# Residual adds gathered on GpSimd under one semaphore, control rows spread over four PE quadrants, and channel-max and statistics work moved earlier

A Trainium2 kernel in raw Bass, reviewed for correctness before it was run.

## The reference

~~~python
import numpy as np
import jax
import jax.numpy as jnp
def _softmax(x, axis=-1):
    return jax.nn.softmax(x, axis=axis)
def _gelu(x):
    return jax.nn.gelu(x, approximate=True)
def _silu(x):
    return jax.nn.silu(x)
def _sigmoid(x):
    return jax.nn.sigmoid(x)
def _layernorm(x, axis=-1, eps=1e-5):
    m = jnp.mean(x, axis=axis, keepdims=True)
    v = jnp.var(x, axis=axis, keepdims=True)
    return (x - m) / jnp.sqrt(v + eps)
def _scatter_add(tgt, idx, src, axis=0):
    return tgt.at[idx].add(src)
def _segment_sum(src, seg, n):
    return jax.ops.segment_sum(src, seg, n)
kernel_name = 'mk_conv_preact_d1_conv_nchw512_abde29'
def setup_inputs(seed: int = 0):
    np.random.seed(seed)
    _w = jnp.asarray
    def _rec_inputs():
        import jax
        import jax.numpy as jnp
        _gk = jax.random.key(seed)
        x = -8.268e-05 + 0.9999 * jax.random.normal(jax.random.fold_in(_gk, 1), (32, 512, 56, 56), jnp.float32)
        return x
    x = _rec_inputs()
    def _L0_conv_setup():
        import jax, jax.numpy as jnp
        import numpy as np
        B, C, H, W = (32, 512, 56, 56)
        key = jax.random.key(seed)
        k1, k2, k3 = jax.random.split(key, 3)
        x = jax.random.normal(k1, (B, C, H, W), dtype=jnp.float32)
        scale = 1.0 / np.sqrt(C)
        W1 = jax.random.normal(k2, (C, C), dtype=jnp.float32) * scale
        W3 = jax.random.normal(k3, (C, C), dtype=jnp.float32) * scale
        return {'x': x, 'W1': W1, 'W3': W3}
    _L0_conv_all = _L0_conv_setup()
    _L0_conv_in = {k: v for k, v in _L0_conv_all.items() if k in ('W1', 'W3', )}
    del _L0_conv_all
    return {
        "x": x,
        "L0_conv_W1": _L0_conv_in["W1"],
        "L0_conv_W3": _L0_conv_in["W3"],
    }
def reference(x, L0_conv_W1, L0_conv_W3):
    import jax
    import jax.numpy as jnp
    def _L0_conv_ref(x, W1, W3):
        import jax, jax.numpy as jnp
        import numpy as np
        B, C, H, W = (32, 512, 56, 56)
        x = jax.nn.relu(x)
        avg_region = jnp.mean(x, axis=(2, 3), keepdims=True)
        peak_region = jnp.max(x, axis=(2, 3), keepdims=True)
        x = jnp.where(peak_region - avg_region < 0.5, 0.0, x)
        cmax = jnp.max(x, axis=1, keepdims=True)
        cmean = jnp.mean(x, axis=1, keepdims=True)
        bb = 1.0 - jnp.exp(-jnp.abs(cmax - cmean))
        x = bb * x
        x_max = jnp.max(x, axis=(2, 3), keepdims=True)
        pooled = jnp.mean(x, axis=(2, 3))
        control1 = jax.nn.sigmoid(pooled @ W1.T)[:, :, None, None]
        control3 = jax.nn.relu(pooled @ W3.T)
        control3 = jnp.where(control3 < 1.0, 1.2, control3)[:, :, None, None]
        thres = control1 * control3 * x_max
        return jnp.where(x < thres, 0.0, x)
    def _gn(v, G=32, eps=1e-5):
        B_, C_, H_, W_ = v.shape
        g = v.reshape(B_, G, C_ // G, H_, W_)
        m = jnp.mean(g, axis=(2, 3, 4), keepdims=True)
        s = jnp.var(g, axis=(2, 3, 4), keepdims=True)
        return ((g - m) / jnp.sqrt(s + eps)).reshape(v.shape)
    def _ln_c(v, eps=1e-6):
        m = jnp.mean(v, axis=1, keepdims=True)
        s = jnp.var(v, axis=1, keepdims=True)
        return (v - m) / jnp.sqrt(s + eps)
    def _ln_t(v, eps=1e-5):
        m = jnp.mean(v, axis=-1, keepdims=True)
        s = jnp.var(v, axis=-1, keepdims=True)
        return (v - m) / jnp.sqrt(s + eps)
    def _to_tokens(v):
        B_, C_, H_, W_ = v.shape
        return v.reshape(B_, C_, H_ * W_).transpose(0, 2, 1)
    def _from_tokens(t, like):
        B_, C_, H_, W_ = like.shape
        return t.transpose(0, 2, 1).reshape(B_, C_, H_, W_)
    x = x + _L0_conv_ref(_gn(x), L0_conv_W1, L0_conv_W3)
    return x
_drawn_inputs = setup_inputs
def setup_inputs(seed=0):
    import zlib
    import numpy as np
    out = dict(_drawn_inputs(seed))
    spreads = {}
    factors = {'L0_conv_W3': 7.162}
    for name, (base, spread) in spreads.items():
        noise = np.random.default_rng([zlib.crc32(name.encode()), seed]).standard_normal(out[name].shape)
        drawn = base * np.exp(spread * noise) if base else spread * noise
        out[name] = jnp.asarray(drawn.astype(out[name].dtype))
    for name, factor in factors.items():
        out[name] = (out[name] * factor).astype(out[name].dtype)
    return out
~~~

## The kernel before

This version passed the check below.

~~~python
from contextlib import ExitStack
import concourse.bass as bass
from concourse import mybir
F32 = mybir.dt.float32
BF16 = mybir.dt.bfloat16
I32 = mybir.dt.int32
ALU = mybir.AluOpType
ACT = mybir.ActivationFunctionType
AX = mybir.AxisListType
P = 128
GROUPS = 32
GN_EPS = 1e-5
PEAK_MARGIN = 0.5
CONTROL_FLOOR = 1.0
CONTROL_DEFAULT = 1.2
CHUNK = 392
BLOCK = 98
SUBSET = 128
BN_CHUNK = 448
SHARED = 1
class Sample:
    def __init__(self, i, parity):
        self.i, self.parity = i, parity
    def count(self, per_sample, upto):
        return self.i * (2 * per_sample) + (self.parity * per_sample + upto)
    def slot_count(self, upto):
        return self.i * 16 + 16 * upto
    def next(self):
        return Sample(self.i, 1) if self.parity == 0 else Sample(self.i + 1, 0)
class Steps:
    def __init__(self, eng, sem, sample, per_sample):
        self.eng, self.sem, self.sample, self.per_sample = eng, sem, sample, per_sample
        self.done = 0
    def step(self, ins):
        self.done += 1
        ins.then_inc(self.sem, 1)
    def wait(self, back=0):
        self.eng.wait_ge(self.sem, self.sample.count(self.per_sample, self.done - back))
def gated_sparsifier(nc, x, w1, w3, out):
    B, C, H, W = x.shape
    HW = H * W
    T = C // P
    TA = T - SHARED
    Q = HW // CHUNK
    J = CHUNK // BLOCK
    NBLK = Q * J
    BANKS = Q // 4
    NG = 4
    GC = Q // NG
    GPIX = GC * CHUNK
    POOLED_GROUPS = [(g, g + 1) for g in range(NG)]
    NPOOL = len(POOLED_GROUPS)
    HALF = HW // 2
    NBN = HW // BN_CHUNK
    PER_GROUP = C // GROUPS
    assert T == 4 and Q == 8 and HW == Q * CHUNK and CHUNK == J * BLOCK and B % 2 == 0
    assert NBN * BN_CHUNK == HW
    x_tiles = x.rearrange("b (t p) h w -> b p t (h w)", p=P)
    out_tiles = out.rearrange("b (t p) h w -> b p t (h w)", p=P)
    with ExitStack() as ctx:
        def sb(name, shape, dt=F32):
            return ctx.enter_context(nc.sbuf_tensor(name, shape, dt))
        def ps(name, shape):
            return ctx.enter_context(nc.psum_tensor(name, shape, F32))
        def sem(name):
            return ctx.enter_context(nc.semaphore(name))
        xs = sb("xs", [P, 2, T, HW])
        rs = sb("rs", [P, SHARED + 2 * TA, HW])
        mx = sb("mx", [P, HW])
        wt = sb("wt", [P, 2, T, C])
        ident = sb("ident", [P, P])
        group_avg = sb("group_avg", [P, P])
        chan_avg = sb("chan_avg", [P, 32])
        ones = sb("ones", [P, 1])
        row_pick = sb("row_pick", [P, 4])
        part_pick = sb("part_pick", [P, 2])
        ident_bf = sb("ident_bf", [P, P], BF16)
        cmean_rows = sb("cmean_rows", [P, BANKS, CHUNK])
        control_sb = cmean_rows[0:64, :, :].rearrange("p b f -> p (b f)")[:, 0:C]
        half_neg = sb("half_neg", [P, T])
        bnst = sb("bnst", [P, 2, NBN, 6])
        bnag = sb("bnag", [P, 2, 2])
        bnsq = sb("bnsq", [P, 2])
        st = sb("st", [P, 2, T])
        gst = sb("gst", [P, 2, T])
        gsq = sb("gsq", [P, T])
        gvar = sb("gvar", [P, T])
        geps = sb("geps", [P, T])
        rstd = sb("rstd", [P, T])
        mrs = sb("mrs", [P, T])
        shift = sb("shift", [P, T])
        rsum = sb("rsum", [P, T])
        peak = sb("peak", [P, T])
        margin = sb("margin", [P, T])
        least = sb("least", [P, 1])
        fails = sb("fails", [P, 1])
        flag = sb("flag", [1, 1], I32)
        fpeak = sb("fpeak", [P, T])
        fmargin = sb("fmargin", [P, T])
        keep = sb("keep", [P, T])
        cmax = sb("cmax", [P, NBLK])
        diff = sb("diff", [P, NBLK])
        negdiff = sb("negdiff", [P, NBLK])
        expd = sb("expd", [P, NBLK])
        bb = sb("bb", [P, NBLK])
        bb_rest = sb("bb_rest", [P, NBLK])
        bb_parts = sb("bb_parts", [P, 3, NBLK], BF16)
        ymax_parts = sb("ymax_parts", [P, T, NG])
        ymax = sb("ymax", [P, T])
        pooled = sb("pooled", [P, T, NPOOL])
        logits = sb("logits", [P, 2 * T])
        exp_neg = sb("exp_neg", [P, T])
        den = sb("den", [P, T])
        control1 = sb("control1", [P, T])
        c3_high = sb("c3_high", [P, T])
        c3_low = sb("c3_low", [P, T])
        control3 = sb("control3", [P, T])
        control = sb("control", [P, T])
        thres = sb("thres", [P, T])
        ps_pix = ps("ps_pix", [P, 4, 512])
        ps_rows = ps("ps_rows", [P, BANKS, 512])
        ps_small = ps("ps_small", [P, 512])
        ps_group = ps("ps_group", [P, 512])
        ps_cols = ps_small[0:BLOCK, 0:NBLK]
        ps_control = ps_small[:, 64:64 + 2 * T].rearrange("p (m t) -> p m t", t=T)
        ps_count = ps_small[0:1, 128:129]
        def turn_banks(part):
            first = 2 * [0, 1, None, 0][part] if part != 2 else None
            return ps_rows[:, :, :] if part == 2 else ps_pix[:, first:first + 2, :]
        x_loaded = [[sem(f"x_loaded_{p}_{t}") for t in range(T)] for p in range(2)]
        x_stored = [[sem(f"x_stored_{p}_{t}") for t in range(T)] for p in range(2)]
        w_loaded = [sem("w1_loaded"), sem("w3_loaded")]
        settled = {e: sem(f"settled_{n}") for n, e in
                   (("pe", nc.tensor), ("dve", nc.vector), ("pool", nc.gpsimd), ("sp", nc.sync))}
        const_step = sem("const_step")
        const_step_pool = sem("const_step_pool")
        mrs_ready = sem("mrs_ready")
        consts_ready = sem("consts_ready")
        ones_ready = sem("ones_ready")
        w_turned = sem("w_turned")
        wt_ready = sem("wt_ready")
        act_step = sem("act_step")
        stats_act = sem("stats_act")
        stats_dve = sem("stats_dve")
        group_sums = sem("group_sums")
        group_copied = sem("group_copied")
        pool_step = sem("pool_step")
        affine_ready = sem("affine_ready")
        relu_done = sem("relu_done")
        fails_ready = sem("fails_ready")
        count_ready = sem("count_ready")
        flag_ready = sem("flag_ready")
        mask_step = sem("mask_step")
        r_final = sem("r_final")
        rows_tried = sem("rows_tried")
        rows_final = sem("rows_final")
        rows_copied = sem("rows_copied")
        cols_ready = sem("cols_ready")
        max_part = sem("max_part")
        turned = sem("turned")
        cmax_part = sem("cmax_part")
        negdiff_ready = sem("negdiff_ready")
        expd_ready = sem("expd_ready")
        bb_ready = sem("bb_ready")
        bb_rows = sem("bb_rows")
        gated = sem("gated")
        pooled_ready = sem("pooled_ready")
        control_rows = sem("control_rows")
        control_copied = sem("control_copied")
        control_ready = sem("control_ready")
        logits_ready = sem("logits_ready")
        exp_neg_ready = sem("exp_neg_ready")
        dve_step = sem("dve_step")
        kept = sem("kept")
        added_dve = sem("added_dve")
        added_pool = sem("added_pool")
        def slot(parity, t):
            return t if t < SHARED else SHARED + TA * parity + (t - SHARED)
        def r_tile(s, t):
            return rs[:, slot(s.parity, t), :]
        DVE_CREDIT = 1
        POOL_CREDIT = 2 * (T - 1)
        def wait_r_slot_free(eng, s, t):
            if t == 0:
                eng.wait_ge(added_dve, s.count(1, 1))
            else:
                eng.wait_ge(added_pool, s.count(T - 1, t))
        def wait_added(eng, s, t):
            if t == 0:
                eng.wait_ge(added_dve, s.count(1, 1 + DVE_CREDIT))
            else:
                eng.wait_ge(added_pool, s.count(T - 1, t + POOL_CREDIT))
        ADD_ORDER = [0, 1, 2, 3]
        STATS_DVE = [1, 2]
        STATS_ACT = [0, 3]
        RELU_ORDER = [1, 2, 3, 0]
        def wait_loaded(eng, s, t):
            eng.wait_ge(x_loaded[s.parity][t], s.slot_count(1))
        def each_sample(eng, body):
            with eng.Fori(0, B // 2 - 1) as i:
                for parity in range(2):
                    body(Sample(i, parity), True, True)
            for parity in range(2):
                body(Sample(B // 2 - 1, parity), parity == 0, False)
        def settle(eng):
            eng.sem_inc(settled[eng], 1)
        block = ctx.enter_context(nc.Block())
        @block.sync
        def _(sp):
            def load(s, t):
                sp.dma_start(xs[:, s.parity, t, :], x_tiles[bass.ds(s.i * 2 + s.parity, 1), :, t, :]
                             .rearrange("b p f -> (b p) f")).then_inc(x_loaded[s.parity][t], 16)
            def store(s, t):
                wait_added(sp, s, t)
                settle(sp)
                sp.dma_start(out_tiles[bass.ds(s.i * 2 + s.parity, 1), :, t, :]
                             .rearrange("b p f -> (b p) f"), xs[:, s.parity, t, :]
                             ).then_inc(x_stored[s.parity][t], 16)
            for t in range(T):
                load(Sample(0, 0), t)
            for m, w in enumerate((w1, w3)):
                sp.dma_start(rs[:, slot(1, SHARED + m), 0:T * C].rearrange("p (k c) -> p k c", k=T),
                             w.rearrange("(k p) c -> p k c", p=P)).then_inc(w_loaded[m], 16)
            for t in range(T):
                load(Sample(0, 1), t)
            def reload(s, t):
                sp.wait_ge(x_stored[s.parity][t], s.slot_count(1))
                settle(sp)
                load(Sample(s.i + 1, s.parity), t)
            def sample(s, _, has_second_next):
                for n, t in enumerate(ADD_ORDER):
                    store(s, t)
                    if has_second_next and n >= 1:
                        reload(s, ADD_ORDER[n - 1])
                if has_second_next:
                    reload(s, ADD_ORDER[-1])
            each_sample(sp, sample)
            for parity in range(2):
                for t in range(T):
                    sp.wait_ge(x_stored[parity][t], 16 * (B // 2))
        @block.tensor
        def _(pe):
            def channel_mean_tile(s, t, last_sem):
                for q in range(Q):
                    b, k = q // 4, q % 4
                    mm = pe.matmul(ps_rows[32 * k:32 * k + 32, b, 0:CHUNK], chan_avg[:, :],
                                   r_tile(s, t)[:, CHUNK * q:CHUNK * (q + 1)],
                                   start=(t == RELU_ORDER[0]), stop=(t == RELU_ORDER[-1]), skip_group_check=True,
                                   tile_position=(0, 32 * k))
                if last_sem is not None:
                    mm.then_inc(last_sem, 1)
            order = RELU_ORDER
            def group_stats(s):
                pe.wait_ge(stats_act, s.count(1, 1))
                pe.wait_ge(stats_dve, s.count(1, 1))
                pe.matmul(ps_group[:, 0:2 * T], group_avg[:, :], st[:, :, :].rearrange("p a t -> p (a t)"),
                          start=True, stop=True).then_inc(group_sums, 1)
            def channel_mean_first(s):
                for n, t in enumerate(order[:-1]):
                    pe.wait_ge(relu_done, s.count(T, n + 1))
                    channel_mean_tile(s, t, None)
            pe.wait_ge(consts_ready, 1)
            pe.wait_ge(ones_ready, 1)
            for m in range(2):
                pe.wait_ge(w_loaded[m], 16)
                for k in range(T):
                    n = T * m + k
                    if n >= 4:
                        pe.wait_ge(wt_ready, n - 3)
                    for c in range(T):
                        mm = pe.transpose(ps_pix[:, n % 4, P * c:P * (c + 1)],
                                          rs[:, slot(1, SHARED + m), C * c + P * k:C * c + P * (k + 1)],
                                          ident[:, :])
                    mm.then_inc(w_turned, 1)
            group_stats(Sample(0, 0))
            channel_mean_first(Sample(0, 0))
            def sample(s, has_next, _):
                pe.wait_ge(fails_ready, s.count(1, 1))
                pe.matmul(ps_count, fails[:, :], ones[:, :], start=True, stop=True).then_inc(count_ready, 1)
                channel_mean_tile(s, order[-1], rows_tried)
                pe.wait_ge(flag_ready, s.count(1, 1))
                settle(pe)
                open_channels = pe.value_load(flag[0:1, 0:1], min_val=0, max_val=P)
                with pe.If(open_channels > 0):
                    pe.wait_ge(r_final, s.count(1, 1))
                    for n, t in enumerate(order):
                        channel_mean_tile(s, t, rows_final if n == T - 1 else None)
                with pe.Else():
                    pe.sem_inc(rows_final, 1)
                pe.wait_ge(rows_copied, s.count(1, 1))
                for b in range(BANKS):
                    for j in range(J):
                        first = 4 * J * b + j
                        mm = pe.matmul(ps_cols[:, first:first + 3 * J + 1:J],
                                       cmean_rows[:, b, BLOCK * j:BLOCK * (j + 1)], row_pick[:, :],
                                       start=True, stop=True)
                mm.then_inc(cols_ready, 1)
                for part in range(4):
                    pe.wait_ge(max_part, s.count(4, part + 1))
                    if part == 3:
                        pe.wait_ge(cmax_part, s.count(4, 1))
                    for n in range(8):
                        blk = 8 * part + n
                        mm = pe.transpose(turn_banks(part)[0:BLOCK, n // 4, P * (n % 4):P * (n % 4 + 1)],
                                          mx[:, BLOCK * blk:BLOCK * (blk + 1)], ident[:, :])
                    mm.then_inc(turned, 1)
                pe.wait_ge(bb_ready, s.count(1, 1))
                for g in range(NG):
                    if g >= 2:
                        pe.wait_ge(gated, s.count(NG * T, T * (g - 1)))
                    for n in range(GC * J):
                        blk = GC * J * g + n
                        for part in range(3):
                            mm = pe.matmul(ps_pix[:, 2 * (g % 2) + n // J, BLOCK * (n % J):BLOCK * (n % J + 1)],
                                           bb_parts[0:BLOCK, part, blk:blk + 1].to_broadcast([BLOCK, P]),
                                           ident_bf[0:BLOCK, 0:BLOCK], start=(part == 0), stop=(part == 2))
                    mm.then_inc(bb_rows, 1)
                for k in range(T):
                    pe.wait_ge(pooled_ready, s.count(T, k + 1))
                    for m in range(2):
                        mm = pe.matmul(ps_rows[32 * m:32 * m + NPOOL, 0, :], pooled[:, k, :], wt[:, m, k, :],
                                       start=(k == 0), stop=(k == T - 1), skip_group_check=True,
                                       tile_position=(0, 32 * m))
                mm.then_inc(control_rows, 1)
                pe.wait_ge(control_copied, s.count(1, 1))
                for c in range(T):
                    mm = pe.matmul(ps_control[:, :, c], control_sb[:, P * c:P * (c + 1)], part_pick[0:64, :],
                                   start=True, stop=True)
                mm.then_inc(control_ready, 1)
                if has_next:
                    group_stats(s.next())
                    channel_mean_first(s.next())
            each_sample(pe, sample)
        @block.scalar
        def _(act):
            def stats(s, t):
                steps = Steps(act, act_step, s, 3)
                steps.done = 2 * STATS_ACT.index(t)
                wait_loaded(act, s, t)
                idle = max(t, SHARED)
                wait_r_slot_free(act, s, idle)
                steps.step(act.activation(r_tile(s, idle), xs[:, s.parity, t, :], ACT.Square,
                                          scale=float(HW) ** -0.5, accum_out=st[:, 1, t:t + 1]))
                steps.wait()
                ins = act.activation(r_tile(s, idle), xs[:, s.parity, t, :], ACT.Identity,
                                     scale=1.0 / HW, accum_out=st[:, 0, t:t + 1])
                if t == STATS_ACT[-1]:
                    ins.then_inc(stats_act, 1)
                else:
                    steps.step(ins)
            def copy_group(s):
                act.wait_ge(group_sums, s.count(1, 1))
                act.activation(gst[:, :, :].rearrange("p a t -> p (a t)"), ps_group[:, 0:2 * T],
                               ACT.Identity).then_inc(group_copied, 1)
            def relu(s):
                act.wait_ge(affine_ready, s.count(1, 1))
                for t in RELU_ORDER:
                    if t != STATS_ACT[1]:
                        wait_r_slot_free(act, s, t)
                    act.activation(r_tile(s, t), xs[:, s.parity, t, :], ACT.Relu, bias=shift[:, t:t + 1],
                                   scale=rstd[:, t:t + 1], accum_out=rsum[:, t:t + 1]).then_inc(relu_done, 1)
            for t in STATS_ACT:
                stats(Sample(0, 0), t)
            copy_group(Sample(0, 0))
            relu(Sample(0, 0))
            act.wait_ge(wt_ready, 2 * T)
            def sample(s, has_next, _):
                act.wait_ge(rows_tried, s.count(1, 1))
                act.wait_ge(rows_final, s.count(1, 1))
                act.activation(cmean_rows[:, :, :], ps_rows[:, :, 0:CHUNK], ACT.Identity).then_inc(rows_copied, 1)
                if has_next:
                    stats(s.next(), STATS_ACT[0])
                act.wait_ge(negdiff_ready, s.count(1, 1))
                act.activation(expd[0:BLOCK, :], negdiff[0:BLOCK, :], ACT.Exp).then_inc(expd_ready, 1)
                for part, (g0, g1) in enumerate(POOLED_GROUPS):
                    for t in range(T):
                        act.wait_ge(gated, s.count(NG * T, T * (g1 - 1) + t + 1))
                        y = r_tile(s, t)[:, GPIX * g0:GPIX * g1]
                        ins = act.activation(y, y, ACT.Identity, accum_out=pooled[:, t, part:part + 1])
                        if part == NPOOL - 1:
                            ins.then_inc(pooled_ready, 1)
                act.wait_ge(control_rows, s.count(1, 1))
                act.activation(control_sb, ps_rows[0:64, 0, :], ACT.Identity).then_inc(control_copied, 1)
                act.wait_ge(logits_ready, s.count(1, 1))
                act.activation(exp_neg[:, :], logits[:, 0:T], ACT.Exp, scale=-1.0).then_inc(exp_neg_ready, 1)
                if has_next:
                    stats(s.next(), STATS_ACT[1])
                    copy_group(s.next())
                    relu(s.next())
            each_sample(act, sample)
        @block.vector
        def _(dve):
            MASK_STEPS = 7
            DVE_STEPS = 21
            dve.memset(chan_avg[:, :], 1.0 / C)
            dve.memset(ps_rows[0:64, 0, :], 0.0)
            dve.memset(half_neg[:, :], -0.5)
            dve.memset(ones[:, :], 1.0).then_inc(ones_ready, 1)
            def bn_chunks(s, t, chunks):
                for c in chunks:
                    ins = dve.bn_stats(bnst[:, t, c, :], xs[:, s.parity, STATS_DVE[t], BN_CHUNK * c:BN_CHUNK * (c + 1)])
                return ins
            def stats_part(s, n):
                per = 2 * NBN
                cut = [0, 1, 5, per]
                for u in range(cut[n], cut[n + 1]):
                    if u % NBN == 0:
                        wait_loaded(dve, s, STATS_DVE[u // NBN])
                    ins = bn_chunks(s, u // NBN, [u % NBN])
                return ins
            def stats_close(s, steps, ins):
                steps.step(ins)
                steps.wait()
                settle(dve)
                for t in range(2):
                    ins = dve.bn_aggr(bnag[:, t, :], bnst[:, t, :, :].rearrange("p c s -> p (c s)"))
                steps.step(ins)
                steps.wait()
                dve.tensor_copy(st[:, 0, 1:3], bnag[:, :, 0])
                steps.step(dve.tensor_tensor(bnsq[:, :], bnag[:, :, 0], bnag[:, :, 0], ALU.mult))
                steps.wait()
                dve.tensor_tensor(st[:, 1, 1:3], bnsq[:, :], bnag[:, :, 1], ALU.add).then_inc(stats_dve, 1)
            first = Sample(0, 0)
            steps = Steps(dve, const_step, first, 0)
            for n in range(3):
                ins = stats_part(first, n)
            stats_close(first, steps, ins)
            for n in range(2 * T):
                dve.wait_ge(w_turned, n + 1)
                dve.tensor_copy(wt[:, n // T, n % T, :], ps_pix[:, n % 4, :]).then_inc(wt_ready, 1)
            dve.sem_inc(added_dve, DVE_CREDIT)
            def mask_channels(s):
                masks = Steps(dve, mask_step, s, MASK_STEPS)
                dve.wait_ge(rows_tried, s.count(1, 1))
                for t in range(T):
                    ins = dve.tensor_reduce(fpeak[:, t:t + 1], r_tile(s, t), AX.X, ALU.max)
                masks.step(ins)
                masks.wait()
                masks.step(dve.scalar_tensor_tensor(fmargin[:, :], rsum[:, :], -1.0 / HW, fpeak[:, :],
                                                    ALU.mult, ALU.add))
                masks.wait()
                masks.step(dve.tensor_scalar(keep[:, :], fmargin[:, :], PEAK_MARGIN, None, ALU.is_ge))
                masks.wait()
                for t in range(T):
                    ins = dve.tensor_scalar(r_tile(s, t), r_tile(s, t), keep[:, t:t + 1], None, ALU.mult)
                masks.step(ins)
                masks.wait()
                return masks
            def sample(s, has_next, _):
                steps = Steps(dve, dve_step, s, DVE_STEPS)
                nxt = s.next() if has_next else None
                dve.wait_ge(relu_done, s.count(T, T))
                a = slot(s.parity, SHARED)
                dve.tensor_reduce(peak[:, 0:SHARED], rs[:, 0:SHARED, 0:SUBSET], AX.X, ALU.max)
                steps.step(dve.tensor_reduce(peak[:, SHARED:T], rs[:, a:a + TA, 0:SUBSET], AX.X, ALU.max))
                steps.wait()
                steps.step(dve.scalar_tensor_tensor(margin[:, :], rsum[:, :], -1.0 / HW, peak[:, :],
                                                    ALU.mult, ALU.add))
                steps.wait()
                steps.step(dve.tensor_reduce(least[:, :], margin[:, :], AX.X, ALU.min))
                steps.wait()
                dve.tensor_scalar(fails[:, :], least[:, :], PEAK_MARGIN, None, ALU.is_lt
                                  ).then_inc(fails_ready, 1)
                def max_step(n, h, after):
                    cols = slice(HALF * h, HALF * (h + 1))
                    prev = r_tile(s, 0) if n == 0 else mx[:, :]
                    if n > 0:
                        after.wait(back=1)
                    return dve.tensor_tensor(mx[:, cols], prev[:, cols], r_tile(s, n + 1)[:, cols], ALU.max)
                steps.step(max_step(0, 0, steps))
                dve.wait_ge(count_ready, s.count(1, 1))
                dve.tensor_copy(flag[:, :], ps_count).then_inc(flag_ready, 1)
                steps.step(max_step(0, 1, steps))
                steps.step(max_step(1, 0, steps))
                steps.step(max_step(1, 1, steps))
                dve.wait_ge(flag_ready, s.count(1, 1))
                settle(dve)
                open_channels = dve.value_load(flag[0:1, 0:1], min_val=0, max_val=P)
                with dve.If(open_channels > 0):
                    masks = mask_channels(s)
                    for n in range(2):
                        for h in range(2):
                            ins = max_step(n, h, masks)
                            if (n, h) == (1, 1):
                                ins.then_inc(r_final, 1)
                            else:
                                masks.step(ins)
                    assert masks.done == MASK_STEPS
                with dve.Else():
                    dve.sem_inc(mask_step, MASK_STEPS)
                    dve.sem_inc(r_final, 1)
                steps.wait()
                dve.wait_ge(r_final, s.count(1, 1))
                for part in range(4):
                    cols = slice(GPIX * part, GPIX * (part + 1))
                    dve.tensor_tensor(mx[:, cols], mx[:, cols], r_tile(s, T - 1)[:, cols], ALU.max
                                      ).then_inc(max_part, 1)
                for part in range(4):
                    dve.wait_ge(turned, s.count(4, part + 1))
                    ins = dve.tensor_reduce(
                        cmax[0:BLOCK, 8 * part:8 * (part + 1)],
                        turn_banks(part)[0:BLOCK, :, :].rearrange("p b (n c) -> p (b n) c", c=P), AX.X, ALU.max)
                    ins.then_inc(cmax_part, 1)
                dve.wait_ge(cmax_part, s.count(4, 4))
                dve.wait_ge(cols_ready, s.count(1, 1))
                steps.step(dve.tensor_tensor(diff[0:BLOCK, :], cmax[0:BLOCK, :], ps_cols, ALU.subtract))
                steps.wait()
                dve.scalar_tensor_tensor(negdiff[0:BLOCK, :], diff[0:BLOCK, :], -1.0, diff[0:BLOCK, :],
                                         ALU.mult, ALU.min).then_inc(negdiff_ready, 1)
                if has_next:
                    stats_part(nxt, 0)
                dve.wait_ge(expd_ready, s.count(1, 1))
                def cols_of(a):
                    return a[0:BLOCK, :]
                dve.tensor_scalar(cols_of(bb), cols_of(expd), -1.0, 1.0, ALU.mult, ALU.add)
                steps.step(dve.tensor_scalar(bb_parts[0:BLOCK, 0, :], cols_of(expd), -1.0, 1.0,
                                             ALU.mult, ALU.add))
                steps.wait()
                dve.tensor_tensor(cols_of(bb_rest), cols_of(bb), bb_parts[0:BLOCK, 0, :], ALU.subtract)
                steps.step(dve.tensor_tensor(bb_parts[0:BLOCK, 1, :], cols_of(bb), bb_parts[0:BLOCK, 0, :],
                                             ALU.subtract))
                steps.wait()
                dve.tensor_tensor(bb_parts[0:BLOCK, 2, :], cols_of(bb_rest), bb_parts[0:BLOCK, 1, :],
                                  ALU.subtract).then_inc(bb_ready, 1)
                if has_next:
                    stats_part(nxt, 1)
                for g in range(NG):
                    dve.wait_ge(bb_rows, s.count(NG, g + 1))
                    settle(dve)
                    b = 2 * (g % 2)
                    for t in range(T):
                        y = r_tile(s, t)[:, GPIX * g:GPIX * (g + 1)].rearrange("p (b f) -> p b f", f=CHUNK)
                        dve.tensor_tensor_reduce(out=y, in0=y, in1=ps_pix[:, b:b + 2, 0:CHUNK], scale=1.0,
                                                 scalar=0.0, op0=ALU.mult, op1=ALU.max,
                                                 accum_out=ymax_parts[:, t, g:g + 1]).then_inc(gated, 1)
                if has_next:
                    stats_close(nxt, steps, stats_part(nxt, 2))
                else:
                    dve.sem_inc(dve_step, 3)
                    steps.done += 3
                dve.wait_ge(gated, s.count(NG * T, NG * T))
                steps.step(dve.tensor_reduce(ymax[:, :], ymax_parts[:, :, :], AX.X, ALU.max))
                dve.wait_ge(control_ready, s.count(1, 1))
                dve.tensor_scalar(logits[:, 0:T], ps_control[:, 0, :], 1.0 / HW, None, ALU.mult
                                  ).then_inc(logits_ready, 1)
                steps.step(dve.tensor_scalar(logits[:, T:2 * T], ps_control[:, 1, :], 1.0 / HW, None, ALU.mult))
                steps.wait()
                dve.scalar_tensor_tensor(c3_high[:, :], logits[:, T:2 * T], CONTROL_FLOOR,
                                         logits[:, T:2 * T], ALU.is_ge, ALU.mult)
                steps.step(dve.tensor_scalar(c3_low[:, :], logits[:, T:2 * T], CONTROL_FLOOR, CONTROL_DEFAULT,
                                             ALU.is_lt, ALU.mult))
                steps.wait()
                steps.step(dve.tensor_tensor(control3[:, :], c3_high[:, :], c3_low[:, :], ALU.add))
                dve.wait_ge(exp_neg_ready, s.count(1, 1))
                steps.step(dve.tensor_scalar(den[:, :], exp_neg[:, :], 1.0, None, ALU.add))
                steps.wait()
                steps.step(dve.reciprocal(control1[:, :], den[:, :]))
                steps.wait()
                steps.step(dve.tensor_tensor(control[:, :], control1[:, :], control3[:, :], ALU.mult))
                steps.wait()
                steps.step(dve.tensor_tensor(thres[:, :], control[:, :], ymax[:, :], ALU.mult))
                steps.wait()
                def keep_tile(t):
                    r = r_tile(s, t)
                    return dve.scalar_tensor_tensor(r, r, thres[:, t:t + 1], r, ALU.is_ge, ALU.mult
                                                    ).then_inc(kept, 1)
                keep_tile(ADD_ORDER[0])
                keep_tile(ADD_ORDER[1])
                keep_tile(ADD_ORDER[2])
                xt = xs[:, s.parity, 0, :]
                dve.wait_ge(kept, s.count(T, 2))
                dve.tensor_tensor(xt, xt, r_tile(s, 0), ALU.add).then_inc(added_dve, 1)
                keep_tile(ADD_ORDER[3])
                assert steps.done == DVE_STEPS, steps.done
            each_sample(dve, sample)
        @block.gpsimd
        def _(pool):
            POOL_STEPS = 4
            pool.memset(ident[:, :], 0.0)
            pool.memset(row_pick[:, :], 0.0)
            pool.memset(part_pick[:, :], 0.0)
            pool.memset(group_avg[:, :], 1.0 / PER_GROUP).then_inc(const_step_pool, 1)
            pool.wait_ge(const_step_pool, 1)
            pool.affine_select(out=ident[:, :], in_=ident[:, :], compare_op=ALU.not_equal, fill=1.0, base=0,
                               pattern=[[-1, P]], channel_multiplier=1)
            pool.affine_select(out=row_pick[:, :], in_=row_pick[:, :], compare_op=ALU.not_equal, fill=1.0,
                               base=0, pattern=[[-32, 4]], channel_multiplier=1)
            blocks = group_avg[:, :].rearrange("p (g c) -> p g c", c=PER_GROUP)
            pool.affine_select(out=blocks, in_=blocks, compare_op=ALU.is_ge, fill=0.0, base=0,
                               pattern=[[-PER_GROUP, P // PER_GROUP], [0, PER_GROUP]], channel_multiplier=1
                               ).then_inc(const_step_pool, 1)
            pool.wait_ge(const_step_pool, 2)
            for n in range(NPOOL):
                pool.affine_select(out=part_pick[:, :], in_=part_pick[:, :], compare_op=ALU.not_equal, fill=1.0,
                                   base=-n, pattern=[[-32, 2]], channel_multiplier=1
                                   ).then_inc(const_step_pool, 1)
                pool.wait_ge(const_step_pool, 3 + n)
            pool.tensor_copy(ident_bf[:, :], ident[:, :])
            pool.affine_select(out=blocks, in_=blocks, compare_op=ALU.is_ge, fill=0.0, base=PER_GROUP - 1,
                               pattern=[[PER_GROUP, P // PER_GROUP], [0, PER_GROUP]], channel_multiplier=-1
                               ).then_inc(consts_ready, 1)
            pool.sem_inc(added_pool, POOL_CREDIT)
            pool.wait_ge(ones_ready, 1)
            def affine(s):
                steps = Steps(pool, pool_step, s, POOL_STEPS)
                pool.wait_ge(group_copied, s.count(1, 1))
                steps.step(pool.tensor_tensor(gsq[:, :], gst[:, 0, :], gst[:, 0, :], ALU.mult))
                steps.wait()
                steps.step(pool.tensor_tensor(gvar[:, :], gst[:, 1, :], gsq[:, :], ALU.subtract))
                steps.wait()
                settle(pool)
                steps.step(pool.tensor_scalar(geps[:, :], gvar[:, :], 0.0, GN_EPS, ALU.max, ALU.add))
                steps.wait()
                pool.tensor_tensor(rstd[:, :], geps[:, :], half_neg[:, :], ALU.pow).then_inc(pool_step, 1)
                steps.done += 1
                steps.wait()
                pool.tensor_tensor(mrs[:, :], gst[:, 0, :], rstd[:, :], ALU.mult).then_inc(mrs_ready, 1)
                pool.wait_ge(mrs_ready, s.count(1, 1))
                settle(pool)
                pool.tensor_scalar(shift[:, :], mrs[:, :], -1.0, 1.0, ALU.mult, ALU.mult
                                   ).then_inc(affine_ready, 1)
                assert steps.done == POOL_STEPS
            affine(Sample(0, 0))
            def sample(s, has_next, _):
                if has_next:
                    affine(s.next())
                for t in range(1, T):
                    pool.wait_ge(kept, s.count(T, ADD_ORDER.index(t) + 1))
                    xt = xs[:, s.parity, t, :]
                    pool.tensor_tensor(xt, xt, r_tile(s, t), ALU.add).then_inc(added_pool, 1)
            each_sample(pool, sample)
_INS = ["x", "L0_conv_W1", "L0_conv_W3"]
def kernel(**inputs):
    import numpy as np
    import concourse.bacc as bacc
    from concourse.bass_utils import run_bass_kernel_spmd
    nc = bacc.Bacc("TRN2", target_bir_lowering=False, num_devices=1, dynamic_dma_scratch_size=1024)
    arrays, args = {}, []
    for name in _INS:
        a = np.ascontiguousarray(inputs[name])
        arrays[f"in_{name}"] = a
        args.append(nc.dram_tensor(f"in_{name}", a.shape, mybir.dt.from_np(a.dtype), kind="ExternalInput").ap())
    shape = inputs["x"].shape
    args.append(nc.dram_tensor("out_0", shape, F32, kind="ExternalOutput").ap())
    gated_sparsifier(nc, *args)
    r = run_bass_kernel_spmd(nc, [arrays], core_ids=[0])
    return r.results[0]["out_0"]
~~~

## The change

The change shortens the tail and the head of each sample. All four residual adds run on GpSimd and count on one semaphore `added`, so VectorE only thresholds. The control projection alternates channel tiles between two pairs of PE column tiles, and a wider `part_pick` sums the halves. VectorE starts the channel maximum as soon as the first two ReLU tiles land, and ScalarE issues the next sample's last square pass before it waits for the control rows.

~~~diff
--- before.py
+++ after.py
@@ -75,9 +75,9 @@
         row_pick = sb("row_pick", [P, 4])
         part_pick = sb("part_pick", [P, 2])
         ident_bf = sb("ident_bf", [P, P], BF16)
         cmean_rows = sb("cmean_rows", [P, BANKS, CHUNK])
-        control_sb = cmean_rows[0:64, :, :].rearrange("p b f -> p (b f)")[:, 0:C]
+        control_sb = cmean_rows[:, :, :].rearrange("p b f -> p (b f)")[:, 0:C]
         half_neg = sb("half_neg", [P, T])
         bnst = sb("bnst", [P, 2, NBN, 6])
         bnag = sb("bnag", [P, 2, 2])
         bnsq = sb("bnsq", [P, 2])
@@ -171,27 +171,19 @@
         logits_ready = sem("logits_ready")
         exp_neg_ready = sem("exp_neg_ready")
         dve_step = sem("dve_step")
         kept = sem("kept")
-        added_dve = sem("added_dve")
-        added_pool = sem("added_pool")
+        added = sem("added")
         def slot(parity, t):
             return t if t < SHARED else SHARED + TA * parity + (t - SHARED)
         def r_tile(s, t):
             return rs[:, slot(s.parity, t), :]
-        DVE_CREDIT = 1
-        POOL_CREDIT = 2 * (T - 1)
+        ADD_CREDIT = 2 * T
         def wait_r_slot_free(eng, s, t):
-            if t == 0:
-                eng.wait_ge(added_dve, s.count(1, 1))
-            else:
-                eng.wait_ge(added_pool, s.count(T - 1, t))
+            before = 1 if t < SHARED else 2
+            eng.wait_ge(added, s.count(T, ADD_CREDIT - T * before + t + 1))
         def wait_added(eng, s, t):
-            if t == 0:
-                eng.wait_ge(added_dve, s.count(1, 1 + DVE_CREDIT))
-            else:
-                eng.wait_ge(added_pool, s.count(T - 1, t + POOL_CREDIT))
-        ADD_ORDER = [0, 1, 2, 3]
+            eng.wait_ge(added, s.count(T, ADD_CREDIT + t + 1))
         STATS_DVE = [1, 2]
         STATS_ACT = [0, 3]
         RELU_ORDER = [1, 2, 3, 0]
         def wait_loaded(eng, s, t):
@@ -227,14 +219,14 @@
                 sp.wait_ge(x_stored[s.parity][t], s.slot_count(1))
                 settle(sp)
                 load(Sample(s.i + 1, s.parity), t)
             def sample(s, _, has_second_next):
-                for n, t in enumerate(ADD_ORDER):
+                for t in range(T):
                     store(s, t)
-                    if has_second_next and n >= 1:
-                        reload(s, ADD_ORDER[n - 1])
+                    if has_second_next and t >= 1:
+                        reload(s, t - 1)
                 if has_second_next:
-                    reload(s, ADD_ORDER[-1])
+                    reload(s, T - 1)
             each_sample(sp, sample)
             for parity in range(2):
                 for t in range(T):
                     sp.wait_ge(x_stored[parity][t], 16 * (B // 2))
@@ -317,38 +309,43 @@
                     mm.then_inc(bb_rows, 1)
                 for k in range(T):
                     pe.wait_ge(pooled_ready, s.count(T, k + 1))
                     for m in range(2):
-                        mm = pe.matmul(ps_rows[32 * m:32 * m + NPOOL, 0, :], pooled[:, k, :], wt[:, m, k, :],
-                                       start=(k == 0), stop=(k == T - 1), skip_group_check=True,
-                                       tile_position=(0, 32 * m))
+                        first = 32 * (m + 2 * (k % 2))
+                        mm = pe.matmul(ps_rows[first:first + NPOOL, 0, :], pooled[:, k, :], wt[:, m, k, :],
+                                       start=(k < 2), stop=(k >= T - 2), skip_group_check=True,
+                                       tile_position=(0, first))
                 mm.then_inc(control_rows, 1)
                 pe.wait_ge(control_copied, s.count(1, 1))
                 for c in range(T):
-                    mm = pe.matmul(ps_control[:, :, c], control_sb[:, P * c:P * (c + 1)], part_pick[0:64, :],
+                    mm = pe.matmul(ps_control[:, :, c], control_sb[:, P * c:P * (c + 1)], part_pick[:, :],
                                    start=True, stop=True)
                 mm.then_inc(control_ready, 1)
                 if has_next:
                     group_stats(s.next())
                     channel_mean_first(s.next())
             each_sample(pe, sample)
         @block.scalar
         def _(act):
-            def stats(s, t):
+            def stats_square(s, t):
                 steps = Steps(act, act_step, s, 3)
                 steps.done = 2 * STATS_ACT.index(t)
+                spare = max(t, SHARED)
                 wait_loaded(act, s, t)
-                idle = max(t, SHARED)
-                wait_r_slot_free(act, s, idle)
-                steps.step(act.activation(r_tile(s, idle), xs[:, s.parity, t, :], ACT.Square,
+                wait_r_slot_free(act, s, spare)
+                steps.step(act.activation(r_tile(s, spare), xs[:, s.parity, t, :], ACT.Square,
                                           scale=float(HW) ** -0.5, accum_out=st[:, 1, t:t + 1]))
-                steps.wait()
-                ins = act.activation(r_tile(s, idle), xs[:, s.parity, t, :], ACT.Identity,
+                return steps
+            def stats_mean(s, t, steps):
+                steps.wait()
+                ins = act.activation(r_tile(s, max(t, SHARED)), xs[:, s.parity, t, :], ACT.Identity,
                                      scale=1.0 / HW, accum_out=st[:, 0, t:t + 1])
                 if t == STATS_ACT[-1]:
                     ins.then_inc(stats_act, 1)
                 else:
                     steps.step(ins)
+            def stats(s, t):
+                stats_mean(s, t, stats_square(s, t))
             def copy_group(s):
                 act.wait_ge(group_sums, s.count(1, 1))
                 act.activation(gst[:, :, :].rearrange("p a t -> p (a t)"), ps_group[:, 0:2 * T],
                                ACT.Identity).then_inc(group_copied, 1)
@@ -378,23 +375,25 @@
                         y = r_tile(s, t)[:, GPIX * g0:GPIX * g1]
                         ins = act.activation(y, y, ACT.Identity, accum_out=pooled[:, t, part:part + 1])
                         if part == NPOOL - 1:
                             ins.then_inc(pooled_ready, 1)
+                if has_next:
+                    steps = stats_square(s.next(), STATS_ACT[1])
                 act.wait_ge(control_rows, s.count(1, 1))
-                act.activation(control_sb, ps_rows[0:64, 0, :], ACT.Identity).then_inc(control_copied, 1)
+                act.activation(control_sb, ps_rows[:, 0, :], ACT.Identity).then_inc(control_copied, 1)
                 act.wait_ge(logits_ready, s.count(1, 1))
                 act.activation(exp_neg[:, :], logits[:, 0:T], ACT.Exp, scale=-1.0).then_inc(exp_neg_ready, 1)
                 if has_next:
-                    stats(s.next(), STATS_ACT[1])
+                    stats_mean(s.next(), STATS_ACT[1], steps)
                     copy_group(s.next())
                     relu(s.next())
             each_sample(act, sample)
         @block.vector
         def _(dve):
             MASK_STEPS = 7
             DVE_STEPS = 21
             dve.memset(chan_avg[:, :], 1.0 / C)
-            dve.memset(ps_rows[0:64, 0, :], 0.0)
+            dve.memset(ps_rows[:, 0, :], 0.0)
             dve.memset(half_neg[:, :], -0.5)
             dve.memset(ones[:, :], 1.0).then_inc(ones_ready, 1)
             def bn_chunks(s, t, chunks):
                 for c in chunks:
@@ -427,9 +426,8 @@
             stats_close(first, steps, ins)
             for n in range(2 * T):
                 dve.wait_ge(w_turned, n + 1)
                 dve.tensor_copy(wt[:, n // T, n % T, :], ps_pix[:, n % 4, :]).then_inc(wt_ready, 1)
-            dve.sem_inc(added_dve, DVE_CREDIT)
             def mask_channels(s):
                 masks = Steps(dve, mask_step, s, MASK_STEPS)
                 dve.wait_ge(rows_tried, s.count(1, 1))
                 for t in range(T):
@@ -448,8 +446,17 @@
                 return masks
             def sample(s, has_next, _):
                 steps = Steps(dve, dve_step, s, DVE_STEPS)
                 nxt = s.next() if has_next else None
+                def max_step(n, h, after):
+                    cols = slice(HALF * h, HALF * (h + 1))
+                    prev = r_tile(s, RELU_ORDER[0]) if n == 0 else mx[:, :]
+                    if n > 0:
+                        after.wait(back=1)
+                    return dve.tensor_tensor(mx[:, cols], prev[:, cols], r_tile(s, RELU_ORDER[n + 1])[:, cols], ALU.max)
+                dve.wait_ge(relu_done, s.count(T, 2))
+                steps.step(max_step(0, 0, steps))
+                steps.step(max_step(0, 1, steps))
                 dve.wait_ge(relu_done, s.count(T, T))
                 a = slot(s.parity, SHARED)
                 dve.tensor_reduce(peak[:, 0:SHARED], rs[:, 0:SHARED, 0:SUBSET], AX.X, ALU.max)
                 steps.step(dve.tensor_reduce(peak[:, SHARED:T], rs[:, a:a + TA, 0:SUBSET], AX.X, ALU.max))
@@ -460,19 +467,11 @@
                 steps.step(dve.tensor_reduce(least[:, :], margin[:, :], AX.X, ALU.min))
                 steps.wait()
                 dve.tensor_scalar(fails[:, :], least[:, :], PEAK_MARGIN, None, ALU.is_lt
                                   ).then_inc(fails_ready, 1)
-                def max_step(n, h, after):
-                    cols = slice(HALF * h, HALF * (h + 1))
-                    prev = r_tile(s, 0) if n == 0 else mx[:, :]
-                    if n > 0:
-                        after.wait(back=1)
-                    return dve.tensor_tensor(mx[:, cols], prev[:, cols], r_tile(s, n + 1)[:, cols], ALU.max)
-                steps.step(max_step(0, 0, steps))
+                steps.step(max_step(1, 0, steps))
                 dve.wait_ge(count_ready, s.count(1, 1))
                 dve.tensor_copy(flag[:, :], ps_count).then_inc(flag_ready, 1)
-                steps.step(max_step(0, 1, steps))
-                steps.step(max_step(1, 0, steps))
                 steps.step(max_step(1, 1, steps))
                 dve.wait_ge(flag_ready, s.count(1, 1))
                 settle(dve)
                 open_channels = dve.value_load(flag[0:1, 0:1], min_val=0, max_val=P)
@@ -492,9 +491,9 @@
                 steps.wait()
                 dve.wait_ge(r_final, s.count(1, 1))
                 for part in range(4):
                     cols = slice(GPIX * part, GPIX * (part + 1))
-                    dve.tensor_tensor(mx[:, cols], mx[:, cols], r_tile(s, T - 1)[:, cols], ALU.max
+                    dve.tensor_tensor(mx[:, cols], mx[:, cols], r_tile(s, RELU_ORDER[T - 1])[:, cols], ALU.max
                                       ).then_inc(max_part, 1)
                 for part in range(4):
                     dve.wait_ge(turned, s.count(4, part + 1))
                     ins = dve.tensor_reduce(
@@ -563,15 +562,10 @@
                 def keep_tile(t):
                     r = r_tile(s, t)
                     return dve.scalar_tensor_tensor(r, r, thres[:, t:t + 1], r, ALU.is_ge, ALU.mult
                                                     ).then_inc(kept, 1)
-                keep_tile(ADD_ORDER[0])
-                keep_tile(ADD_ORDER[1])
-                keep_tile(ADD_ORDER[2])
-                xt = xs[:, s.parity, 0, :]
-                dve.wait_ge(kept, s.count(T, 2))
-                dve.tensor_tensor(xt, xt, r_tile(s, 0), ALU.add).then_inc(added_dve, 1)
-                keep_tile(ADD_ORDER[3])
+                for t in range(T):
+                    keep_tile(t)
                 assert steps.done == DVE_STEPS, steps.done
             each_sample(dve, sample)
         @block.gpsimd
         def _(pool):
@@ -589,18 +583,18 @@
             pool.affine_select(out=blocks, in_=blocks, compare_op=ALU.is_ge, fill=0.0, base=0,
                                pattern=[[-PER_GROUP, P // PER_GROUP], [0, PER_GROUP]], channel_multiplier=1
                                ).then_inc(const_step_pool, 1)
             pool.wait_ge(const_step_pool, 2)
-            for n in range(NPOOL):
+            for n in range(2 * NPOOL):
                 pool.affine_select(out=part_pick[:, :], in_=part_pick[:, :], compare_op=ALU.not_equal, fill=1.0,
-                                   base=-n, pattern=[[-32, 2]], channel_multiplier=1
-                                   ).then_inc(const_step_pool, 1)
+                                   base=-(n % NPOOL) - 64 * (n // NPOOL), pattern=[[-32, 2]],
+                                   channel_multiplier=1).then_inc(const_step_pool, 1)
                 pool.wait_ge(const_step_pool, 3 + n)
             pool.tensor_copy(ident_bf[:, :], ident[:, :])
             pool.affine_select(out=blocks, in_=blocks, compare_op=ALU.is_ge, fill=0.0, base=PER_GROUP - 1,
                                pattern=[[PER_GROUP, P // PER_GROUP], [0, PER_GROUP]], channel_multiplier=-1
                                ).then_inc(consts_ready, 1)
-            pool.sem_inc(added_pool, POOL_CREDIT)
+            pool.sem_inc(added, ADD_CREDIT)
             pool.wait_ge(ones_ready, 1)
             def affine(s):
                 steps = Steps(pool, pool_step, s, POOL_STEPS)
                 pool.wait_ge(group_copied, s.count(1, 1))
@@ -623,12 +617,12 @@
             affine(Sample(0, 0))
             def sample(s, has_next, _):
                 if has_next:
                     affine(s.next())
-                for t in range(1, T):
-                    pool.wait_ge(kept, s.count(T, ADD_ORDER.index(t) + 1))
+                for t in range(T):
+                    pool.wait_ge(kept, s.count(T, t + 1))
                     xt = xs[:, s.parity, t, :]
-                    pool.tensor_tensor(xt, xt, r_tile(s, t), ALU.add).then_inc(added_pool, 1)
+                    pool.tensor_tensor(xt, xt, r_tile(s, t), ALU.add).then_inc(added, 1)
             each_sample(pool, sample)
 _INS = ["x", "L0_conv_W1", "L0_conv_W3"]
 def kernel(**inputs):
     import numpy as np
~~~

## The check

The check is the build for the chip, then a run in the instruction-level simulator with its race detector on. The run must end, and the outputs must be finite and agree with the reference within bounds. The ways it can end:

A. it passes
B. a data race: two accesses to the same memory (SBUF, PSUM or DRAM) that nothing orders, a PSUM bank conflict among them
C. a semaphore race: a wait that different increments can meet, or an increment or clear that is not ordered with a wait and can change what the wait sees
D. deadlock or hang: instructions wait on each other for ever, whether the build finds the cycle, the simulator stops, or the run times out
E. NaN or inf turns up in an output or on the way
F. wrong values: finite, but they differ from the reference by more than the check allows
G. a read of memory that was never written or still holds another tile's data, or an access out of bounds
H. the build refuses the kernel: no space, an operand or instruction that the hardware rules do not allow, or a check of the builder such as low-precision accumulation
I. the chip stops the program with an error

## The review, before the run

Let n = 2i + parity.

**`added` counts.** Only Pool increments it: a credit of 8, then four adds per sample in order t = 0..3.
- `wait_added` asks for 4n + 8 + t + 1, which is exactly add (n, t).
- `wait_r_slot_free` for t = 0 asks for 4n + 5, which is add (n−1, 0). This suits the shared slot.
- For t ≥ 1 it asks for 4n + t + 1, which is add (n−2, t). This suits the parity slots.
- For n = 0 and 1 the credit covers every case except (1, 0), which rightly needs one real add.

No name from the old scheme is left behind.

**Deadlock.** Pool runs `affine(n+1)` before the adds of n. That needs `group_copied(n+1)`, which ScalarE issues before `relu(n+1)`. Tile 0 comes last in `RELU_ORDER`, and it waits for add (n, 0). That add needs only `affine(n+1)` and `kept`, so there is no cycle.

The early `stats_square(s.next(), 3)` waits for the load of (n+1, 3) and for add (n−1, 3). Both follow from `kept(n−1)` and SP's body of n−1, and nothing later in ScalarE's sample n feeds them.

**ScalarE step counts.** The square of tile 3 is step 3, and `stats_mean` waits for 3 on the same `Steps` object. The square writes `st[:, 1, 3]` after `copy_group(n)` has seen the PE read of `st`. Its scratch slot is free by the `added` wait.

**VectorE maximum.** `relu_done` at `count(T, 2)` means tiles 1 and 2, matching `RELU_ORDER[0:2]`.
- `mx` is free, because the previous sample waited for all four `turned`.
- Steps are now 1 and 2 (first maxima), 3 to 5 (peak, margin, least), 6 and 7 (second maxima).
- `wait(back=1)` asks for 4 and then 5, which covers steps 1 and 2.
- The total stays at 21. The mask branch still takes 7 steps.
- The final pass uses tile 0, so all four tiles enter.

**Control rows (least trusted).** The output rows start at 32·(m + 2·(k % 2)). Tiles k = 0, 2 go to quadrants 0 and 1, and k = 1, 3 go to quadrants 2 and 3. Each quadrant gets one `start` (k < 2) and one accumulating matmul. The Trainium skill's PSUM page says that a first matmul clears bits only in its own bank and quadrants, so k = 1 cannot disturb k = 0. `channel_mean_tile` already relies on this.

`part_pick` gets ones where p = n % 4 + 64·(n // 4) + 32m. That gives rows 0–3 and 64–67 for m = 0, and rows 32–35 and 96–99 for m = 1, an exact match. Its waits run 3..10 against one increment each.

**Unwritten reads.** ScalarE now copies all of `ps_rows[:, 0, :]`, and unpicked rows are multiplied by 0, so they must be finite.
- Part 2 transposes fill partitions 0..97 over 512 columns.
- Partitions 98..127 have channel means in columns 0..391.
- Columns 392..511 there hold only the start-up `dve.memset(ps_rows[:, 0, :], 0.0)`, which now covers all partitions. PE is ordered behind it by `ones_ready`. Clearing written-bits leaves the data.

**`ps_rows` and `cmean_rows` ordering.** `bb_ready` puts VectorE's reads of part 2 before the control matmuls. `control_copied` holds PE back from the next channel means. PE reads `cmean_rows` before `control_rows`, and ScalarE's next overwrite follows `logits_ready`, which follows `control_ready`. Widening to partitions 64..127 adds no unordered access.

**`xs`.** The add waits for `kept`, the store for `added`, and the reload for `x_stored`. Earlier readers precede `kept`.

**Build.** Tile positions 64 and 96 are legal 32-column positions already used by the channel means. No allocation grows.

**Numerics.** Only the fp32 summation order of the logits changes.

Chances: A 88%, B 3%, C 1%, D 2%, E 1%, F 2%, G 1%, H 2%, I 0%.
Forecast: A

## The result

The version passed the check.

## Why

No run with a part left out is shown. What follows rests on the printed code, on the pass, and on the earlier version having passed. Write n = 2i + parity.

**One semaphore for the adds.** Only Pool raises `added`: a credit of 8, then four adds per sample in order of t. `eng.wait_ge(added, s.count(T, ADD_CREDIT + t + 1))` asks for 4n + 8 + t + 1, which is add (n, t). For a slot of its own parity, `before = 1 if t < SHARED else 2` gives 4n + t + 1, which is add (n−2, t). For the shared slot it gives 4n + 5, which is add (n−1, 0). Using 2 for tile 0 would have let ReLU overwrite the shared slot before the previous sample's add had read it (not run).

**No cycle.** Pool's `affine(s.next())` stands before the adds of the current sample. It waits for `group_copied`, which ScalarE raises in `copy_group(s.next())`, ahead of `relu(s.next())`. Among ScalarE's waits, only that ReLU's, on tile 0, is for an add of the current sample; SP's stores wait for these adds too, but the adds do not wait for those stores. `kept` needs `exp_neg_ready`, which ScalarE has already raised by then.

**The early square.** It goes to the next sample's tile 3 slot, released by add (n−1, 3). Its input was reloaded in SP's body of sample n−1; for n = 0 the credit and the start-up load stand in. It is step 3 of `act_step`, and `stats_mean` waits on that same count. The old `st` has been consumed, because `copy_group(n)` waited for `group_sums`.

**The early maximum.** `dve.wait_ge(relu_done, s.count(T, 2))` covers tiles 1 and 2, the first two of `RELU_ORDER`, and `max_step` now indexes through that list. Keeping tiles 0 and 1 would have read tile 0 before its ReLU (not run). With five steps done, `after.wait(back=1)` asks for 4 and later for 5, so both first maxima are finished. `mx` is free, since the sample before waited for every `turned`.

**Control rows.** `first = 32 * (m + 2 * (k % 2))` gives quadrants 0 and 1 to k = 0, 2 and quadrants 2 and 3 to k = 1, 3. `start=(k < 2)` opens each quadrant once. Leaving `k == 0` would have made quadrants 2 and 3 add onto what earlier matmuls left there, wherever the written-bits were still set (not run). `part_pick` has ones at 0–3 and 64–67 for m = 0, and at 32–35 and 96–99 for m = 1. These are exactly the written rows.

**The wide copy.** ScalarE now reads all of `ps_rows[:, 0, :]`. Part 2's transposes fill partitions 0 to 97. The channel means fill columns 0 to 391 everywhere. Partitions 98 to 127 in columns 392 to 511 hold only `dve.memset(ps_rows[:, 0, :], 0.0)`, apart from the control rows 98 and 99. With the memset left at 64 partitions, the copy would have met never-written PSUM, and a zero in `part_pick` does not cancel NaN (not run).

**Not settled.** Whether the `open_channels > 0` branch was ever entered is not shown. By the code its counts still add up: `MASK_STEPS` is 7 on both sides. Whether the change saves time is not shown either.

## On a chip

Nothing shown is a run on a chip. The Trainium skill's page "SBUF — State Buffer" says that a VectorE instruction with two SBUF inputs contends with a GpSimd instruction that reads SBUF, so the gain from giving the fourth add to Pool is open. The widened copy does not lean on PSUM left by an earlier kernel, since the code zeroes the part of bank 0 that nothing else writes before the copy reads it.

## The review in hindsight

The forecast was right. The deciding step was the one under "Unwritten reads". The review asked what the widened ScalarE copy reads outside the picked rows, subtracted the areas that transposes and channel means fill, and was left with partitions 98 to 127 in columns 392 to 511. It then found the widened memset as their cover and `ones_ready` as its order before PE.

The other step that carried weight was turning each `added` wait into the index of an add, for the shared slot and the parity slots separately. Together with the deadlock trace this closed the merge of two semaphores into one.

The review checked the mask branch's step count but did not say that the test inputs may never enter it. It is a small gap: if the branch was not entered, its correctness rests on reading alone, and the pass does not confirm it.

## What to carry to other kernels

When a read is widened over PSUM and the extra rows are to be cancelled by zero weights, list which instruction writes every partition and column of the new area; zero times NaN is still NaN. When matmuls are spread over more quadrants of a PSUM bank, with one accumulation chain in each, check that each chain opens with its own matmul with the clearing flag (or, on trn2, runs onto PSUM set to 0 with no clearing flag on any matmul), and that no second clearing matmul lands in the same bank and quadrant while the chain is open, as the Trainium skill's PSUM page lays down for such chains. When two progress semaphores become one, turn every wait into the number of the event it means, once for each depth of buffer reuse, and trace again which engine's program order now stands before those events.
